# Moving the staging of step 2's input rows out of `h1` into `xT` and `pq`, with earlier reloads and a reordered end of the first pass

A Trainium2 kernel in raw Bass for eight cores, reviewed for correctness before it was run.

## The reference

~~~python
import numpy as np
import jax
import jax.numpy as jnp
def _softmax(x, axis=-1):
    return jax.nn.softmax(x, axis=axis)
def _gelu(x):
    return jax.nn.gelu(x, approximate=True)
def _silu(x):
    return jax.nn.silu(x)
def _sigmoid(x):
    return jax.nn.sigmoid(x)
def _layernorm(x, axis=-1, eps=1e-5):
    m = jnp.mean(x, axis=axis, keepdims=True)
    v = jnp.var(x, axis=axis, keepdims=True)
    return (x - m) / jnp.sqrt(v + eps)
def _scatter_add(tgt, idx, src, axis=0):
    return tgt.at[idx].add(src)
def _segment_sum(src, seg, n):
    return jax.ops.segment_sum(src, seg, n)
kernel_name = 'mk_recurrent_d1_jaxref_1024_ae3cca'
def setup_inputs(seed: int = 0):
    np.random.seed(seed)
    _w = jnp.asarray
    def _L0_attn_setup():
        import jax, jax.numpy as jnp
        import numpy as np
        B_SZ, L, H, P = (4, 4096, 1024, 1024)
        R_MIN, R_MAX, MAX_PHASE = (0.0, 1.0, 6.28)
        key = jax.random.key(seed)
        ks = jax.random.split(key, 8)
        inputs = jax.random.normal(ks[0], (B_SZ, L, H), dtype=jnp.float32)
        u1 = jax.random.uniform(ks[1], (P,))
        nu = -0.5 * jnp.log(u1 * (R_MAX ** 2 - R_MIN ** 2) + R_MIN ** 2)
        nu_log = jnp.log(nu)
        u2 = jax.random.uniform(ks[2], (P,))
        theta_log = jnp.log(MAX_PHASE * u2)
        B_re = jax.random.normal(ks[3], (P, H)) * jnp.sqrt(0.5 / P)
        B_im = jax.random.normal(ks[4], (P, H)) * jnp.sqrt(0.5 / P)
        C_re = jax.random.normal(ks[5], (H, P)) * jnp.sqrt(1.0 / H)
        C_im = jax.random.normal(ks[6], (H, P)) * jnp.sqrt(1.0 / H)
        D = jax.random.normal(ks[7], (H,))
        diag_lambda = jnp.exp(-jnp.exp(nu_log) + 1j * jnp.exp(theta_log))
        gamma_log = jnp.log(jnp.sqrt(1.0 - jnp.abs(diag_lambda) ** 2))
        return {'inputs': inputs, 'nu_log': nu_log.astype(jnp.float32), 'theta_log': theta_log.astype(jnp.float32), 'B_re': B_re.astype(jnp.float32), 'B_im': B_im.astype(jnp.float32), 'C_re': C_re.astype(jnp.float32), 'C_im': C_im.astype(jnp.float32), 'D': D.astype(jnp.float32), 'gamma_log': gamma_log.astype(jnp.float32)}
    _L0_attn_in = _L0_attn_setup()
    def _L0_ffn_setup():
        import jax, jax.numpy as jnp
        import numpy as np
        HIDDEN = 1024
        INTER = 4096
        key = jax.random.key(seed)
        k1, k2, k3, k4, k5 = jax.random.split(key, 5)
        hidden_states = jax.random.normal(k1, (4, 2048, HIDDEN), dtype=jnp.float32)
        W1 = jax.random.normal(k2, (HIDDEN, INTER), dtype=jnp.float32) * (1.0 / np.sqrt(HIDDEN))
        b1 = jax.random.normal(k3, (INTER,), dtype=jnp.float32) * 0.02
        W2 = jax.random.normal(k4, (INTER, HIDDEN), dtype=jnp.float32) * (1.0 / np.sqrt(INTER))
        b2 = jax.random.normal(k5, (HIDDEN,), dtype=jnp.float32) * 0.02
        return {'hidden_states': hidden_states, 'W1': W1, 'b1': b1, 'W2': W2, 'b2': b2}
    _L0_ffn_in = _L0_ffn_setup()
    _d = {
        "L0_attn_inputs": _L0_attn_in["inputs"],
        "L0_attn_nu_log": _L0_attn_in["nu_log"],
        "L0_attn_theta_log": _L0_attn_in["theta_log"],
        "L0_attn_B_re": _L0_attn_in["B_re"],
        "L0_attn_B_im": _L0_attn_in["B_im"],
        "L0_attn_C_re": _L0_attn_in["C_re"],
        "L0_attn_C_im": _L0_attn_in["C_im"],
        "L0_attn_D": _L0_attn_in["D"],
        "L0_attn_gamma_log": _L0_attn_in["gamma_log"],
        "L0_ffn_W1": _L0_ffn_in["W1"],
        "L0_ffn_b1": _L0_ffn_in["b1"],
        "L0_ffn_W2": _L0_ffn_in["W2"],
        "L0_ffn_b2": _L0_ffn_in["b2"],
    }
    _x0 = _d["L0_attn_inputs"]
    _d["L0_attn_inputs"] = jax.random.normal(jax.random.fold_in(jax.random.key(seed), 1), (8, 8192, 1024), dtype=_x0.dtype)
    del _x0
    return _d
def reference(L0_attn_inputs, L0_attn_nu_log, L0_attn_theta_log, L0_attn_B_re, L0_attn_B_im, L0_attn_C_re, L0_attn_C_im, L0_attn_D, L0_attn_gamma_log, L0_ffn_W1, L0_ffn_b1, L0_ffn_W2, L0_ffn_b2):
    def _L0_attn_ref(inputs, nu_log, theta_log, B_re, B_im, C_re, C_im, D, gamma_log):
        import jax, jax.numpy as jnp
        import numpy as np
        B_SZ, L, H, P = (4, 4096, 1024, 1024)
        R_MIN, R_MAX, MAX_PHASE = (0.0, 1.0, 6.28)
        batch_size, input_length, _ = inputs.shape
        Lambda = jnp.exp(-jnp.exp(nu_log) + 1j * jnp.exp(theta_log))
        Bmat = B_re + 1j * B_im
        Cmat = C_re + 1j * C_im
        gamma = jnp.exp(gamma_log)
        B_norm = Bmat * gamma[:, None]
        def apply_step(elem_i, elem_j):
            a_i, bu_i = elem_i
            a_j, bu_j = elem_j
            return (a_j * a_i, a_j * bu_i + bu_j)
        Ls = jnp.broadcast_to(Lambda, (batch_size, input_length, Lambda.shape[0]))
        Bu = jnp.einsum('ph,blh->blp', B_norm, inputs.astype(B_norm.dtype))
        _, xs = jax.lax.associative_scan(apply_step, (Ls, Bu), axis=1)
        Cx = jnp.einsum('hp,blp->blh', Cmat, xs).real
        Du = D * inputs
        return Cx + Du
    def _L0_ffn_ref(hidden_states, W1, b1, W2, b2):
        import jax, jax.numpy as jnp
        import numpy as np
        HIDDEN = 1024
        INTER = 4096
        h = jax.nn.relu(jnp.einsum('bsh,hi->bsi', hidden_states, W1) + b1)
        return jnp.einsum('bsi,ih->bsh', h, W2) + b2
    x = L0_attn_inputs
    xn = _layernorm(x, axis=-1)
    s = _L0_attn_ref(xn, L0_attn_nu_log, L0_attn_theta_log, L0_attn_B_re, L0_attn_B_im, L0_attn_C_re, L0_attn_C_im, L0_attn_D, L0_attn_gamma_log)
    g = _silu(_L0_ffn_ref(xn, L0_ffn_W1, L0_ffn_b1, L0_ffn_W2, L0_ffn_b2))
    x = x + s * g
    return x
~~~

## The kernel before

This version passed the check below.

~~~python
import numpy as np
from contextlib import ExitStack
import concourse.bass as bass
import concourse.mybir as mybir
from concourse.bass_utils import run_bass_kernel_spmd
F32 = mybir.dt.float32
BF16 = mybir.dt.bfloat16
AF = mybir.ActivationFunctionType
ALU = mybir.AluOpType
H = 1024
I = 4096
T = 8192
N = 512
NSTEP = T // N
CH = H // 128
CI = I // 128
TB = N // 128
EPS = 1e-5
PI = float(np.pi)
TWO_PI = float(2 * np.pi)
RND_M = 12582912.0
ORDER = []
for _i in range(4):
    ORDER += [("B", _i), ("W1", 2 * _i), ("W1", 2 * _i + 1)]
ORDER += [("W2", _i) for _i in range(8)] + [("C", _i) for _i in range(4)]
NCH = len(ORDER)
PLACE = {c: i for i, c in enumerate(ORDER)}
RING = 6
FIRST = 3
PASSES = NSTEP - 1
def build_program():
    nc = bass.Bass("TRN2", target_bir_lowering=False)
    x_d = nc.dram_tensor("x", [T, H], F32, kind="ExternalInput")
    w_d = nc.dram_tensor("w", [NCH, 128, 4096], F32, kind="ExternalInput")
    par_d = nc.dram_tensor("par", [128, 56], F32, kind="ExternalInput")
    dv_d = nc.dram_tensor("Dv", [H], F32, kind="ExternalInput")
    b2_d = nc.dram_tensor("b2", [H], F32, kind="ExternalInput")
    out_d = nc.dram_tensor("out", [T, H], F32, kind="ExternalOutput")
    wb_d = nc.dram_tensor("wb", [NCH, 128, 4096], BF16, kind="Internal")
    es = ExitStack()
    spot = [(nc.sbuf_base + 31) // 32 * 32]
    def sb(name, shape, dtype):
        at = spot[0]
        size = shape[1] * (4 if dtype == F32 else 2)
        spot[0] = (at + size + 31) // 32 * 32
        place[name] = at
        return nc.alloc_sbuf_tensor_at(name, shape, dtype, offset=at)
    def sb_over(name, shape, dtype, under, plus=0):
        return nc.alloc_sbuf_tensor_at(name, shape, dtype, offset=place[under] + plus)
    place = {}
    def sem(name):
        return es.enter_context(nc.semaphore(name))
    ring = [sb(f"ring{i}", [128, 4096], BF16) for i in range(RING)]
    cS = sb("cS", [128, CH * N], F32)
    sS = sb("sS", [128, CH * N], F32)
    pq = sb("pq", [128, 4 * N], F32)
    yy = sb("yy", [128, 2 * N], F32)
    xsr = sb("xsr", [128, CH * N], BF16)
    xsi = sb("xsi", [128, CH * N], BF16)
    h1 = sb("h1", [128, CI * N], BF16)
    xt = [sb(f"xt{i}", [128, TB * H], F32) for i in range(2)]
    h1B = sb_over("h1B", [128, CI * N], BF16, "xt0")
    ggA1 = sb_over("ggA1", [128, 2048], F32, "h1")
    x2 = sb_over("x2", [128, TB * H], F32, "h1", 8192)
    ggB1 = sb_over("ggB1", [128, 2048], F32, "h1", 24576)
    xn = sb("xn", [128, TB * H], BF16)
    xT = sb("xT", [128, CH * N], BF16)
    gg = sb("gg", [128, TB * 512], F32)
    xnB = sb_over("xnB", [128, TB * H], BF16, "gg")
    xTB, xsrB, xsiB = ring[3], ring[4], ring[5]
    ggB = sb_over("ggB", [128, 2048], F32, "ring3")
    d_rep = sb("d_rep", [128, H], F32)
    b2_rep = sb("b2_rep", [128, H], F32)
    par = sb("par_s", [128, 56], F32)
    ab = sb("ab", [128, 64], F32)
    st = sb("st", [128, 48], F32)
    carry = sb("carry", [128, 2 * CH], F32)
    lad = sb("lad", [128, 10 * 16], F32)
    tiny8 = sb("tiny8", [128, 8], F32)
    tiny = sb("tiny", [128, 2], F32)
    lnp = sb("lnp", [128, 24], F32)
    gmv = sb("gmv", [128, 24], F32)
    ident = sb("ident", [128, 128], BF16)
    PS = es.enter_context(nc.psum_tensor("PS", [128, 4096], F32))
    def bk(b, n=1):
        return PS[:, b * 512:(b + n) * 512]
    d_par = sem("d_par")
    d_rows = sem("d_rows")
    d_x0 = [sem(f"d_x0_{i}") for i in range(2 * TB)]
    d_x2 = sem("d_x2")
    d_again = [sem(f"d_again{i}") for i in range(2)]
    d_x = [sem(f"d_x{i}") for i in range(2)]
    d_cast = [sem(f"d_cast{i}") for i in range(FIRST)]
    d_w = [sem(f"d_w{i}") for i in range(RING)]
    d_keep = [sem(f"d_keep{i}") for i in range(FIRST)]
    d_xT = sem("d_xT")
    d_out = sem("d_out")
    d_outA = sem("d_outA")
    d_b0 = sem("d_b0")
    t_bu = sem("t_bu")
    t_w1 = sem("t_w1")
    t_w2c = sem("t_w2c")
    t_w2 = sem("t_w2")
    t_cre = sem("t_cre")
    t_c = sem("t_c")
    t_xT = sem("t_xT")
    a_tab = sem("a_tab")
    a_vv = sem("a_vv")
    a_h1 = sem("a_h1")
    a_sqrt = sem("a_sqrt")
    a_norm = sem("a_norm")
    a_xT = sem("a_xT")
    a_g = sem("a_g")
    v_seq = sem("v_seq")
    v_tab = sem("v_tab")
    v_eps = sem("v_eps")
    v_ln = sem("v_ln")
    v_u = sem("v_u")
    v_xs = sem("v_xs")
    v_f = sem("v_f")
    v_c = sem("v_c")
    v_out = sem("v_out")
    p_id = sem("p_id")
    nu, th, gam, b1 = par[:, 0:8], par[:, 8:16], par[:, 16:24], par[:, 24:56]
    r_tab = ab[:, 0:8]
    gam_t = ab[:, 8:16]
    c512 = ab[:, 16:24]
    sdp = ab[:, 32:48]
    def x_rows(k, tb):
        return bass.AP(x_d.ap().tensor, (k * N + tb * 128) * H, [[H, 128], [1, H]])
    def x_landed(k):
        return d_x[k % 2], 16 * TB * (k // 2)
    def out_rows(k, tb, first=0, last=H):
        return bass.AP(out_d.ap().tensor, (k * N + tb * 128) * H + first,
                       [[H, 128], [1, last - first]])
    def consumed(n):
        k, (kind, i) = n // NCH + 1, ORDER[n % NCH]
        if n < NCH:
            if kind == "B":
                return t_bu, 4 * i + 4
            if kind == "W1":
                return t_w1, 8 * i + 8
            if kind == "W2":
                if i % 4 < 3:
                    return t_w2c, 2 * (3 * (i // 4) + i % 4) + 2
                return t_w2, 8 * (i // 4) + 8
            if i % 2 == 0:
                return t_cre, i // 2 + 1
            return t_c, 8 * (i // 2) + 8
        if kind == "B":
            return t_bu, 8 * k + 2 * i + 2
        if kind == "W1":
            return t_w1, 32 * k + 4 * i + 4
        if kind == "W2":
            if i % 4 < 3:
                return t_w2c, 6 * k + 3 * (i // 4) + i % 4 + 1
            return t_w2, 8 * k + 4 * (i // 4) + 4
        return t_c, 8 * k + 4 * (i // 2) + 4
    def slot(n):
        return ring[n % (FIRST if n < NCH else RING)]
    def landed(n):
        if n < NCH:
            return d_cast[n % FIRST], 16 * (n // FIRST + 1)
        return d_w[n % RING], 16 * ((n - NCH) // RING + 1)
    def kept(c):
        return d_keep[c % FIRST], 16 * (c // FIRST + 1)
    def gate_at(j, h, tb):
        g = ((gg, ggB), (ggA1, ggB1))[h][j]
        return g[:, tb * 512:(tb + 1) * 512]
    def sync_program(eng):
        def copy_of(c):
            return bass.AP(wb_d.ap().tensor, c * 128 * 4096, [[4096, 128], [1, 4096]])
        def keep(c):
            eng.wait_ge(*landed(c))
            eng.dma_start(copy_of(c), slot(c)[:, :]).then_inc(d_keep[c % FIRST], 16)
        def slot_free(n):
            if n < NCH + FIRST:
                eng.wait_ge(*consumed(n - FIRST))
                eng.wait_ge(*kept(n - FIRST))
            elif n == NCH + 3:
                eng.wait_ge(v_out, 8)
            elif n < NCH + RING:
                eng.wait_ge(t_c, 16)
            else:
                eng.wait_ge(*consumed(n - RING))
        def transpose(k):
            eng.wait_ge(t_w1, 32 * k)
            for tb in range(TB):
                eng.wait_ge(a_norm, TB * k + tb + 1)
                eng.dma_start_transpose(
                    bass.AP(xT, tb * 128, [[CH * N, 128], [N, CH], [1, 128]]),
                    xn[:, tb * H:(tb + 1) * H]).then_inc(d_xT, 16)
        for tb in range(TB):
            eng.dma_start(xt[0][:, tb * H:(tb + 1) * H], x_rows(0, tb)).then_inc(d_x0[tb], 16)
        eng.wait_ge(d_b0, 16)
        for tb in range(TB):
            eng.dma_start(xt[1][:, tb * H:(tb + 1) * H], x_rows(1, tb)).then_inc(d_x0[TB + tb], 16)
        for c in range(NCH):
            if c == 21:
                eng.wait_ge(t_w2, 12)
                for tb in range(TB):
                    eng.dma_start(x2[:, tb * H:(tb + 1) * H], x_rows(2, tb)).then_inc(d_x2, 16)
            if c == 22:
                eng.wait_ge(t_w2, 16)
                for j in range(2):
                    for tb in range(TB):
                        eng.dma_start(xt[j][:, tb * H:(tb + 1) * H], x_rows(j, tb)
                                      ).then_inc(d_again[j], 16)
            if c == 23:
                transpose(2)
            keep(c)
        for n in range(NCH, NCH * PASSES):
            k, c = n // NCH + 1, n % NCH
            slot_free(n)
            if n < 2 * NCH:
                eng.wait_ge(*kept(c))
            eng.dma_start(ring[n % RING][:, :], copy_of(c)).then_inc(d_w[n % RING], 16)
            if c == 22 and k + 1 < NSTEP:
                transpose(k + 1)
            if k == 2 and c == 5:
                for tb in range(TB):
                    eng.wait_ge(v_out, 8 + tb + 1)
                    eng.dma_start(out_rows(0, tb), xt[0][:, tb * H:(tb + 1) * H]
                                  ).then_inc(d_outA, 16)
            if c in (6, 7):
                for tb in (2 * c - 12, 2 * c - 11):
                    eng.wait_ge(v_out, 8 * (k - 1) + 4 + tb + 1)
                    eng.dma_start(out_rows(k - 1, tb), xt[(k - 1) % 2][:, tb * H:(tb + 1) * H]
                                  ).then_inc(d_out, 16)
            if k == 2 and c == 8:
                eng.wait_ge(d_outA, 16 * TB)
                for tb in range(TB):
                    eng.dma_start(xt[0][:, tb * H:(tb + 1) * H], x_rows(2, tb)).then_inc(d_x[0], 16)
            if c in (9, 11, 13, 15) and k + 1 < NSTEP:
                eng.wait_ge(d_out, 16 * TB * (k - 1))
                tb = (c - 9) // 2
                eng.dma_start(xt[(k + 1) % 2][:, tb * H:(tb + 1) * H], x_rows(k + 1, tb)
                              ).then_inc(d_x[(k + 1) % 2], 16)
        k = NSTEP - 1
        for h in range(2):
            for tb in range(TB):
                eng.wait_ge(v_out, 8 * k + 4 * h + tb + 1)
                o = h * 512
                eng.dma_start(out_rows(k, tb, o, o + 512),
                              xt[k % 2][:, tb * H + o:tb * H + o + 512]).then_inc(d_out, 16)
        eng.wait_ge(d_rows, 32)
        eng.wait_ge(d_out, 16 * TB * NSTEP)
    def gpsimd_program(eng):
        eng.memset(pq[:, 0:128], 1.0).then_inc(p_id, 1)
        eng.wait_ge(p_id, 1)
        eng.affine_select(pq[:, 128:256], pq[:, 0:128], [[1, 128]], ALU.is_equal, 0.0,
                          base=0, channel_multiplier=-1).then_inc(p_id, 1)
        eng.wait_ge(d_x0[1], 16)
        for n in range(NCH):
            if n >= FIRST:
                eng.wait_ge(*consumed(n - FIRST))
                eng.wait_ge(*kept(n - FIRST))
            o = 0
            if n == 0:
                o = 2048
                eng.dma_start(ring[0][:, :o], bass.AP(w_d.ap().tensor, 0, [[4096, 128], [1, o]])
                              ).then_inc(d_b0, 16)
            eng.dma_start(slot(n)[:, o:],
                          bass.AP(w_d.ap().tensor, n * 128 * 4096 + o,
                                  [[4096, 128], [1, 4096 - o]])
                          ).then_inc(d_cast[n % FIRST], 16)
            if n == 4:
                for dst, src in ((d_rep, dv_d), (b2_rep, b2_d)):
                    eng.dma_start(dst[:, :], bass.AP(src.ap().tensor, 0, [[0, 128], [1, H]])
                                  ).then_inc(d_rows, 16)
    def tensor_program(eng):
        def chunk(k, kind, i):
            n = max(k - 1, 0) * NCH + PLACE[(kind, i)]
            eng.wait_ge(*landed(n))
            return slot(n)
        def transposes(j, c):
            if j == 1 or c >= 4:
                eng.wait_ge(a_xT, 8 * j + c - 3)
            src = (xn, xnB)[j]
            for tb in range(TB):
                inst = eng.matmul(bk(4 + c % 4)[:, tb * 128:(tb + 1) * 128],
                                  src[:, tb * H + c * 128:tb * H + (c + 1) * 128],
                                  ident[:, :], start=True, stop=True)
            inst.then_inc(t_xT, 1)
        def bu_two(j, i, w):
            x = (xT, xTB)[j]
            for mi in range(2):
                if (j, i, mi) == (0, 0, 0):
                    continue
                if i >= 1:
                    eng.wait_ge(a_h1, 8 * (2 * i - 1) + 4 * j + 2 * mi + 2)
                for comp in range(2):
                    for kc in range(CH):
                        if (j, i, mi, comp) == (1, 0, 0, 0):
                            eng.wait_ge(a_xT, 8 + min(CH, max(6, kc + 1)))
                        o = mi * 2048 + comp * 1024 + kc * 128
                        inst = eng.matmul(bk(4 * j + 2 * mi + comp), w[:, o:o + 128],
                                          x[:, kc * N:(kc + 1) * N],
                                          start=(kc == 0), stop=(kc == CH - 1))
                inst.then_inc(t_bu, 1)
        def w1_two(j, i, w):
            x = (xT, xTB)[j]
            for ml in range(4):
                if i % 2 == 0:
                    eng.wait_ge(a_vv, 2 * i + 2 * j + ml // 2 + 1)
                else:
                    eng.wait_ge(a_h1, 8 * (i - 1) + 4 * j + ml + 1)
                for kc in range(CH):
                    o = ml * 1024 + kc * 128
                    inst = eng.matmul(bk(4 * j + ml), w[:, o:o + 128],
                                      x[:, kc * N:(kc + 1) * N],
                                      start=(kc == 0), stop=(kc == CH - 1))
                inst.then_inc(t_w1, 1)
                if (j, i) == (0, 0) and ml in (1, 2):
                    eng.wait_ge(a_norm, 2 * TB)
                    for c in range(4 * ml - 4, 4 * ml):
                        transposes(1, c)
        def w2_two(j, i, w):
            hh = (h1, h1B)[j]
            q, h = i % 4, i // 4
            if h == 0:
                eng.wait_ge(a_h1, 8 * (2 * q + 1) + 4 * j + 4)
            for tb in range(TB):
                if i == 0:
                    eng.wait_ge(a_h1, 56 + 4 * j + tb + 1)
                if i == 4:
                    eng.wait_ge(v_f, 4 * j + tb + 1)
                for kl in range(8):
                    o = (q * 8 + kl) * N + tb * 128
                    inst = eng.matmul(bk(4 * j + tb), hh[:, o:o + 128], w[:, kl * 512:(kl + 1) * 512],
                                      start=(q == 0 and kl == 0), stop=(q == 3 and kl == 7),
                                      skip_group_check=True)
                if q == 3:
                    inst.then_inc(t_w2, 1)
            if q < 3:
                inst.then_inc(t_w2c, 1)
        def cx_two(j, i, w):
            comp, h = i % 2, i // 2
            xs = ((xsr, xsi), (xsrB, xsiB))[j][comp]
            for tb in range(TB):
                if i == 0:
                    eng.wait_ge(v_f, 8 + 4 * j + tb + 1)
                if i == 2:
                    eng.wait_ge(v_c, 4 * j + tb + 1)
                for pc in range(CH):
                    o = pc * N + tb * 128
                    inst = eng.matmul(bk(4 * j + tb), xs[:, o:o + 128], w[:, pc * 512:(pc + 1) * 512],
                                      start=(comp == 0 and pc == 0),
                                      stop=(comp == 1 and pc == CH - 1), skip_group_check=True)
                if comp == 1:
                    inst.then_inc(t_c, 1)
            if comp == 0 and j == 1:
                inst.then_inc(t_cre, 1)
        def first_pass():
            bu_first()
            eng.wait_ge(a_xT, 8)
            b, w = chunk(0, "B", 0), None
            bu_two(0, 0, b)
            w = chunk(0, "W1", 0)
            w1_two(0, 0, w)
            bu_two(1, 0, b)
            w1_two(1, 0, w)
            for kind, i in ORDER[2:]:
                w = chunk(0, kind, i)
                if (kind, i) == ("C", 0):
                    eng.wait_ge(v_xs, 16)
                for j in range(2):
                    if kind == "B":
                        bu_two(j, i, w)
                    elif kind == "W1":
                        w1_two(j, i, w)
                    elif kind == "W2":
                        w2_two(j, i, w)
                    else:
                        cx_two(j, i, w)
        def bu_first():
            eng.wait_ge(d_b0, 16)
            w = ring[0]
            for c in range(4):
                transposes(0, c)
            for kc in range(CH):
                eng.wait_ge(a_xT, kc + 1)
                for comp in range(2):
                    inst = eng.matmul(bk(comp), w[:, comp * 1024 + kc * 128:
                                                  comp * 1024 + kc * 128 + 128],
                                      xT[:, kc * N:(kc + 1) * N],
                                      start=(kc == 0), stop=(kc == CH - 1))
                if kc + 4 < CH:
                    transposes(0, kc + 4)
            inst.then_inc(t_bu, 1)
        def bu(k, i):
            w = chunk(k, "B", i)
            for mi in range(2):
                m = 2 * i + mi
                if m >= 2:
                    eng.wait_ge(a_vv, 8 * k + m - 1)
                else:
                    eng.wait_ge(v_c, 8 * (k - 1) + 2 * m + 2)
                for comp in range(2):
                    for kc in range(CH):
                        o = mi * 2048 + comp * 1024 + kc * 128
                        inst = eng.matmul(bk(2 * (m % 2) + comp), w[:, o:o + 128],
                                          xT[:, kc * N:(kc + 1) * N],
                                          start=(kc == 0), stop=(kc == CH - 1))
                inst.then_inc(t_bu, 1)
        def w1(k, i):
            w = chunk(k, "W1", i)
            for ml in range(4):
                mi = 4 * i + ml
                if mi >= 4:
                    eng.wait_ge(a_h1, 32 * k + mi - 3)
                else:
                    eng.wait_ge(v_c, 8 * (k - 1) + 4 + mi + 1)
                for kc in range(CH):
                    o = ml * 1024 + kc * 128
                    inst = eng.matmul(bk(4 + mi % 4), w[:, o:o + 128],
                                      xT[:, kc * N:(kc + 1) * N],
                                      start=(kc == 0), stop=(kc == CH - 1))
                inst.then_inc(t_w1, 1)
        def w2(k, i):
            w = chunk(k, "W2", i)
            q = i % 4
            if i < 4:
                eng.wait_ge(a_h1, 32 * k + 8 * q + 8)
            for tb in range(TB):
                for kl in range(8):
                    o = (q * 8 + kl) * N + tb * 128
                    inst = eng.matmul(bk(i - q + tb), h1[:, o:o + 128], w[:, kl * 512:(kl + 1) * 512],
                                      start=(q == 0 and kl == 0), stop=(q == 3 and kl == 7),
                                      skip_group_check=True)
                if q == 3:
                    inst.then_inc(t_w2, 1)
            if q < 3:
                inst.then_inc(t_w2c, 1)
        def cx(k, h):
            w = [chunk(k, "C", 2 * h), chunk(k, "C", 2 * h + 1)]
            for tb in range(TB):
                eng.wait_ge(v_f, 8 * k + 4 * h + tb + 1)
                for comp, xs in ((0, xsr), (1, xsi)):
                    for pc in range(CH):
                        o = pc * N + tb * 128
                        inst = eng.matmul(bk(4 * h + tb), xs[:, o:o + 128],
                                          w[comp][:, pc * 512:(pc + 1) * 512],
                                          start=(comp == 0 and pc == 0),
                                          stop=(comp == 1 and pc == CH - 1))
                inst.then_inc(t_c, 1)
        eng.wait_ge(v_tab, 1)
        eng.wait_ge(a_norm, TB)
        first_pass()
        for k in range(2, NSTEP):
            eng.wait_ge(d_xT, 16 * TB * (k - 1))
            for i in range(4):
                bu(k, i)
                w1(k, 2 * i)
                w1(k, 2 * i + 1)
            eng.wait_ge(a_vv, 8 * (k + 1))
            for i in range(8):
                w2(k, i)
            eng.wait_ge(v_xs, 8 * (k + 1))
            cx(k, 0)
            cx(k, 1)
    def scalar_program(eng):
        def ln_root(k):
            o = 8 * (k % 3)
            eng.wait_ge(v_eps, k + 2 * TB - 1)
            eng.activation(lnp[:, o:o + 4], lnp[:, o:o + 4], AF.Sqrt).then_inc(a_sqrt, 1)
        def norm(k):
            eng.wait_ge(v_ln, k + 2 * TB - 1)
            eng.wait_ge(v_u, 8 * k)
            if k > 2:
                eng.wait_ge(d_xT, 16 * TB * (k - 2))
            src = x2 if k == 2 else xt[k % 2]
            for tb in range(TB):
                o = 8 * (k % 3) + tb
                eng.activation(xn[:, tb * H:(tb + 1) * H], src[:, tb * H:(tb + 1) * H],
                               AF.Identity, scale=lnp[:, o:o + 1], bias=lnp[:, o + 4:o + 5]
                               ).then_inc(a_norm, 1)
        def first_root(b):
            o = 8 * (b // TB) + b % TB
            eng.wait_ge(v_eps, b + 1)
            eng.activation(lnp[:, o:o + 1], lnp[:, o:o + 1], AF.Sqrt).then_inc(a_sqrt, 1)
        def first_norm(b):
            j, tb = b // TB, b % TB
            o = 8 * j + tb
            eng.wait_ge(v_ln, b + 1)
            eng.activation((xn, xnB)[j][:, tb * H:(tb + 1) * H], xt[j][:, tb * H:(tb + 1) * H],
                           AF.Identity, scale=lnp[:, o:o + 1], bias=lnp[:, o + 4:o + 5]
                           ).then_inc(a_norm, 1)
        def evict_xT(j, c):
            eng.wait_ge(t_xT, 8 * j + c + 1)
            eng.activation((xT, xTB)[j][:, c * N:(c + 1) * N], bk(4 + c % 4), AF.Identity
                           ).then_inc(a_xT, 1)
        def evict_vv_two(j, m):
            eng.wait_ge(t_bu, 4 * (m // 2) + 2 * j + m % 2 + 1)
            if m >= 4:
                eng.wait_ge(v_u, 2 * (m - 4) + j + 1)
            v = (xn, xnB)[j][:, (m % 4) * 2 * N:(m % 4 + 1) * 2 * N]
            eng.activation(v, bk(4 * j + 2 * (m % 2), 2), AF.Identity,
                           scale=gam_t[:, m:m + 1]).then_inc(a_vv, 1)
        def evict_h1_two(j, i, ml):
            mi = 4 * i + ml
            eng.wait_ge(t_w1, 8 * i + 4 * j + ml + 1)
            eng.activation((h1, h1B)[j][:, mi * N:(mi + 1) * N], bk(4 * j + ml), AF.Relu,
                           bias=b1[:, mi:mi + 1]).then_inc(a_h1, 1)
        def gate_two(j, h):
            for tb in range(TB):
                g = gate_at(j, h, tb)
                eng.wait_ge(v_f, 8 * h + 4 * j + tb + 1)
                eng.activation(g, g, AF.Silu).then_inc(a_g, 1)
        def evict_vv(k, m):
            eng.wait_ge(t_bu, 8 * k + m + 1)
            eng.wait_ge(v_u, 8 * k + m - 3)
            v = xn[:, (m % 4) * 2 * N:(m % 4 + 1) * 2 * N]
            eng.activation(v, bk(2 * (m % 2), 2), AF.Identity,
                           scale=gam_t[:, m:m + 1]).then_inc(a_vv, 1)
        def evict_h1(k, mi):
            if k == 2 and mi in (0, 24):
                eng.wait_ge(v_out, 12 if mi == 0 else 16)
            eng.wait_ge(t_w1, 32 * k + mi + 1)
            eng.activation(h1[:, mi * N:(mi + 1) * N], bk(4 + mi % 4), AF.Relu,
                           bias=b1[:, mi:mi + 1]).then_inc(a_h1, 1)
        def gate(k, h):
            for tb in range(TB):
                eng.wait_ge(v_f, 8 * k + 4 * h + tb + 1)
                g = gg[:, tb * 512:(tb + 1) * 512]
                eng.activation(g, g, AF.Silu).then_inc(a_g, 1)
        eng.dma_start(par[:, :], par_d.ap()).then_inc(d_par, 16)
        eng.wait_ge(d_par, 16)
        eng.activation(nu, nu, AF.Exp).then_inc(a_tab, 1)
        eng.wait_ge(a_tab, 1)
        eng.activation(r_tab, nu, AF.Exp, scale=-1.0).then_inc(a_tab, 1)
        eng.activation(gam_t, gam, AF.Exp).then_inc(a_tab, 1)
        eng.activation(th, th, AF.Exp).then_inc(a_tab, 1)
        first_root(0)
        first_norm(0)
        first_root(1)
        first_root(2)
        first_norm(1)
        first_root(3)
        first_norm(2)
        first_norm(3)
        eng.wait_ge(v_tab, 3)
        eng.activation(lad[:, 8:16], ab[:, 48:56], AF.Sin).then_inc(a_tab, 1)
        eng.activation(lad[:, 0:8], ab[:, 56:64], AF.Sin).then_inc(a_tab, 1)
        for c in range(CH):
            evict_xT(0, c)
        first_root(4)
        first_norm(4)
        evict_vv_two(0, 0)
        first_root(5)
        first_norm(5)
        first_root(6)
        first_norm(6)
        evict_vv_two(0, 1)
        first_root(7)
        first_norm(7)
        evict_h1_two(0, 0, 0)
        evict_h1_two(0, 0, 1)
        for c in range(4):
            evict_xT(1, c)
        evict_h1_two(0, 0, 2)
        for c in range(4, CH):
            evict_xT(1, c)
        evict_h1_two(0, 0, 3)
        evict_vv_two(1, 0)
        evict_vv_two(1, 1)
        for ml in range(4):
            evict_h1_two(1, 0, ml)
        for kind, i in ORDER[2:12]:
            for j in range(2):
                if kind == "B":
                    evict_vv_two(j, 2 * i)
                    evict_vv_two(j, 2 * i + 1)
                else:
                    for ml in range(4):
                        evict_h1_two(j, i, ml)
        for h in range(2):
            for j in range(2):
                gate_two(j, h)
        ln_root(2)
        norm(2)
        for k in range(2, NSTEP):
            for i in range(4):
                evict_vv(k, 2 * i)
                evict_vv(k, 2 * i + 1)
                for ml in range(8):
                    evict_h1(k, 8 * i + ml)
            if k + 1 < NSTEP:
                ln_root(k + 1)
                norm(k + 1)
            gate(k, 0)
            gate(k, 1)
    def vector_program(eng):
        count = {}
        def mark(inst, sem_=v_seq):
            count[sem_.name] = count.get(sem_.name, 0) + 1
            inst.then_inc(sem_, 1)
            return sem_, count[sem_.name]
        def view(t, off, dims):
            return bass.AP(t, off, dims)
        def mv(k, tb):
            o = 8 * (k % 3) + 2 * tb
            return gmv[:, o:o + 2]
        def ln_stats(k):
            if k == 2:
                eng.wait_ge(d_x2, 16 * TB)
            else:
                eng.wait_ge(*x_landed(k))
            src = x2 if k == 2 else xt[k % 2]
            for tb in range(TB):
                for j in range(2):
                    done = mark(eng.bn_stats(st[:, tb * 12 + 6 * j:tb * 12 + 6 * j + 6],
                                             src[:, tb * H + 512 * j:tb * H + 512 * j + 512]))
            o = 8 * (k % 3)
            eng.wait_ge(*done)
            for tb in range(TB):
                agg = mark(eng.bn_aggr(mv(k, tb), st[:, tb * 12:tb * 12 + 12]))
            eng.wait_ge(*agg)
            mark(eng.tensor_scalar(lnp[:, o:o + 4], view(gmv, o + 1, [[24, 128], [2, 4]]), EPS, None,
                                   ALU.add), v_eps)
        def ln_finish(k):
            o = 8 * (k % 3)
            eng.wait_ge(a_sqrt, k + 2 * TB - 1)
            t = mark(eng.reciprocal(lnp[:, o:o + 4], lnp[:, o:o + 4]))
            eng.wait_ge(*t)
            mark(eng.scalar_tensor_tensor(lnp[:, o + 4:o + 8], view(gmv, o, [[24, 128], [2, 4]]),
                                          -1.0, lnp[:, o:o + 4], ALU.mult, ALU.mult), v_ln)
        def first_stats(b):
            j, tb = b // TB, b % TB
            o = 8 * j + tb
            eng.wait_ge(d_x0[b], 16)
            for half in range(2):
                t = mark(eng.bn_stats(st[:, tb * 12 + 6 * half:tb * 12 + 6 * half + 6],
                                      xt[j][:, tb * H + 512 * half:tb * H + 512 * half + 512]))
            eng.wait_ge(*t)
            t = mark(eng.bn_aggr(mv(j, tb), st[:, tb * 12:tb * 12 + 12]))
            eng.wait_ge(*t)
            mark(eng.tensor_scalar(lnp[:, o:o + 1], gmv[:, 8 * j + 2 * tb + 1:8 * j + 2 * tb + 2],
                                   EPS, None, ALU.add), v_eps)
        def first_finish(b):
            j, tb = b // TB, b % TB
            o = 8 * j + tb
            eng.wait_ge(a_sqrt, b + 1)
            t = mark(eng.reciprocal(lnp[:, o:o + 1], lnp[:, o:o + 1]))
            eng.wait_ge(*t)
            mark(eng.scalar_tensor_tensor(lnp[:, o + 4:o + 5],
                                          gmv[:, 8 * j + 2 * tb:8 * j + 2 * tb + 1],
                                          -1.0, lnp[:, o:o + 1], ALU.mult, ALU.mult), v_ln)
        def angles():
            wrap = ab[:, 48:56]
            cw = ab[:, 56:64]
            rnd = tiny8[:, :]
            eng.wait_ge(a_tab, 4)
            t = mark(eng.tensor_scalar(rnd, th, 1.0 / TWO_PI, None, ALU.mult))
            eng.wait_ge(*t)
            t = mark(eng.tensor_scalar(rnd, rnd, RND_M, -RND_M, ALU.add, ALU.add))
            eng.wait_ge(*t)
            t = mark(eng.scalar_tensor_tensor(wrap, rnd, -TWO_PI, th, ALU.mult, ALU.add), v_tab)
            eng.wait_ge(*t)
            t = mark(eng.tensor_scalar(cw, wrap, PI / 2, None, ALU.add))
            eng.wait_ge(*t)
            t = mark(eng.tensor_scalar(rnd, cw, 1.0 / TWO_PI, None, ALU.mult))
            eng.wait_ge(*t)
            t = mark(eng.tensor_scalar(rnd, rnd, RND_M, -RND_M, ALU.add, ALU.add))
            eng.wait_ge(*t)
            mark(eng.scalar_tensor_tensor(cw, rnd, -TWO_PI, cw, ALU.mult, ALU.add), v_tab)
        def double(lv, first, rows):
            n = 1 << lv
            def seg(tab, at):
                return view(tab, first * N + at, [[CH * N, 128], [N, rows], [1, n]])
            def each(off):
                return view(lad, lv * 16 + off + first, [[160, 128], [1, rows], [0, n]])
            ta = view(pq, 0, [[4 * N, 128], [n, rows], [1, n]])
            tb_ = view(pq, 2 * N, [[4 * N, 128], [n, rows], [1, n]])
            mark(eng.tensor_tensor(ta, seg(sS, 0), each(8), ALU.mult))
            mark(eng.tensor_tensor(tb_, seg(cS, 0), each(8), ALU.mult))
            t = mark(eng.tensor_tensor(seg(cS, n), seg(cS, 0), each(0), ALU.mult))
            u = mark(eng.tensor_tensor(seg(sS, n), seg(sS, 0), each(0), ALU.mult))
            eng.wait_ge(*t)
            mark(eng.tensor_tensor(seg(cS, n), seg(cS, n), ta, ALU.subtract))
            eng.wait_ge(*u)
            t = mark(eng.tensor_tensor(seg(sS, n), seg(sS, n), tb_, ALU.add))
            eng.wait_ge(*t)
        def ladder():
            mark(eng.memset(view(cS, 0, [[CH * N, 128], [N, CH]]), 1.0))
            t = mark(eng.memset(view(sS, 0, [[CH * N, 128], [N, CH]]), 0.0))
            mark(eng.memset(carry[:, :], 0.0))
            eng.wait_ge(a_tab, 6)
            for lv in range(9):
                c, s = lad[:, lv * 16:lv * 16 + 8], lad[:, lv * 16 + 8:lv * 16 + 16]
                o = lv * 16 + 16
                eng.wait_ge(*t)
                mark(eng.tensor_tensor(st[:, 0:8], c, c, ALU.mult))
                mark(eng.tensor_tensor(st[:, 8:16], s, s, ALU.mult))
                t = mark(eng.tensor_tensor(st[:, 16:24], c, s, ALU.mult))
                eng.wait_ge(*t)
                mark(eng.tensor_tensor(lad[:, o:o + 8], st[:, 0:8], st[:, 8:16], ALU.subtract))
                t = mark(eng.tensor_scalar(lad[:, o + 8:o + 16], st[:, 16:24], 2.0, None,
                                           ALU.mult))
            eng.wait_ge(*t)
        def tables():
            for lv in range(6):
                double(lv, 0, CH)
            mark(eng.tensor_copy(c512, lad[:, 144:152]))
            mark(eng.tensor_scalar(view(ab, 32, [[64, 128], [2, 8]]), lad[:, 152:160], -1.0, None,
                                   ALU.mult))
            mark(eng.tensor_copy(view(ab, 33, [[64, 128], [2, 8]]), lad[:, 152:160]))
        def tables_high(first):
            for lv in range(6, 9):
                double(lv, first, 4)
        P1, P2 = pq[:, 0:2 * N], pq[:, 2 * N:4 * N]
        def state(k, m):
            u = (m % 4) * 2 * N
            vv, sr, si = (xnB, xsrB, xsiB) if k == 1 else (xn, xsr, xsi)
            us = view(vv, u + N, [[TB * H, 128], [-N, 2], [1, N]])
            cc = view(cS, m * N, [[CH * N, 128], [0, 2], [1, N]])
            ss = view(sS, m * N, [[CH * N, 128], [0, 2], [1, N]])
            p1 = view(pq, 0, [[4 * N, 128], [N, 2], [1, N]])
            p2 = view(pq, 2 * N, [[4 * N, 128], [N, 2], [1, N]])
            y3 = view(yy, 0, [[2 * N, 128], [N, 2], [1, N]])
            ys = view(yy, N, [[2 * N, 128], [-N, 2], [1, N]])
            u3 = view(vv, u, [[TB * H, 128], [N, 2], [1, N]])
            eng.wait_ge(a_vv, 8 * k + m + 1 if k >= 2 else 4 * (m // 2) + 2 * k + m % 2 + 1)
            mark(eng.tensor_tensor(p1, u3, cc, ALU.mult))
            t = mark(eng.tensor_tensor(p2, us, ss, ALU.mult), v_u)
            eng.wait_ge(*t)
            tr = mark(eng.tensor_tensor(P1[:, 0:N], P1[:, 0:N], P2[:, 0:N], ALU.add))
            ti = mark(eng.tensor_tensor(P1[:, N:], P1[:, N:], P2[:, N:], ALU.subtract))
            for j, t in ((0, tr), (1, ti)):
                w = P1[:, j * N:(j + 1) * N]
                rb, wb = bass.broadcast_tensor_aps(r_tab[:, m:m + 1], w)
                eng.wait_ge(*t)
                y = mark(eng.tensor_tensor_scan(yy[:, j * N:(j + 1) * N], rb, wb,
                                                carry[:, 2 * m + j:2 * m + j + 1],
                                                ALU.mult, ALU.add))
            eng.wait_ge(*y)
            e = view(yy, N - 1, [[2 * N, 128], [N, 2]])
            e_s = view(yy, 2 * N - 1, [[2 * N, 128], [-N, 2]])
            t = mark(eng.tensor_tensor(tiny[:, :], e_s, sdp[:, 2 * m:2 * m + 2], ALU.mult))
            q = mark(eng.tensor_tensor(p1, y3, cc, ALU.mult))
            eng.wait_ge(*t)
            mark(eng.scalar_tensor_tensor(carry[:, 2 * m:2 * m + 2], e, c512[:, m:m + 1], tiny[:, :],
                                          ALU.mult, ALU.add))
            q = mark(eng.tensor_tensor(p2, ys, ss, ALU.mult))
            eng.wait_ge(*q)
            if m == 0 and k >= 2:
                eng.wait_ge(t_c, 8 * k)
            mark(eng.tensor_tensor(sr[:, m * N:(m + 1) * N], P1[:, 0:N], P2[:, 0:N], ALU.subtract))
            t = mark(eng.scalar_tensor_tensor(si[:, m * N:(m + 1) * N], P1[:, N:], -1.0, P2[:, N:],
                                              ALU.mult, ALU.subtract), v_xs)
            eng.wait_ge(*t)
        def skipped(h, tb):
            if h == 1 and tb < 2:
                return yy[:, tb * 512:(tb + 1) * 512]
            b = tb - 2 * h
            return pq[:, b * 512:(b + 1) * 512]
        def skip(k, h, tb):
            o = tb * H + h * 512
            return mark(eng.scalar_tensor_tensor(skipped(h, tb) if k >= 2 else skipped(0, tb),
                                                 xt[k % 2][:, o:o + 512], mv(k, tb)[:, 0:1],
                                                 d_rep[:, h * 512:(h + 1) * 512],
                                                 ALU.subtract, ALU.mult))
        def gate_in(k, h, tb):
            eng.wait_ge(t_w2, 8 * k + 4 * h + tb + 1)
            mark(eng.tensor_tensor(gg[:, tb * 512:(tb + 1) * 512], bk(4 * h + tb),
                                   b2_rep[:, h * 512:(h + 1) * 512], ALU.add), v_f)
        def gate_in_two(j, h, tb):
            eng.wait_ge(t_w2, 8 * h + 4 * j + tb + 1)
            if h == 1 and j == 0:
                eng.wait_ge(t_w2, 12)
            mark(eng.tensor_tensor(gate_at(j, h, tb), bk(4 * j + tb),
                                   b2_rep[:, h * 512:(h + 1) * 512], ALU.add), v_f)
        def add_up(k, x, d, bank, g, tb, made):
            p = 8 * (k % 3) + tb
            t = mark(eng.scalar_tensor_tensor(d, d, lnp[:, p:p + 1], bank, ALU.mult, ALU.add), v_c)
            eng.wait_ge(*t)
            eng.wait_ge(a_g, made)
            t = mark(eng.tensor_tensor(d, d, g, ALU.mult))
            eng.wait_ge(*t)
            t = mark(eng.tensor_tensor(x, x, d, ALU.add), v_out)
            eng.wait_ge(*t)
        def combine(k, h, tb):
            o = tb * H + h * 512
            eng.wait_ge(t_c, 8 * k + 4 * h + tb + 1)
            add_up(k, xt[k % 2][:, o:o + 512], skipped(h, tb), bk(4 * h + tb),
                   gg[:, tb * 512:(tb + 1) * 512], tb, 8 * k + 4 * h + tb + 1)
        def combine_two(j, h, tb):
            o = tb * H + h * 512
            made = 8 * h + 4 * j + tb + 1
            eng.wait_ge(t_c, made)
            add_up(j, xt[j][:, o:o + 512], skipped(0, tb), bk(4 * j + tb), gate_at(j, h, tb),
                   tb, made)
        def first_pass():
            for m in range(CH):
                if m % 4 == 0:
                    tables_high(m)
                state(0, m)
                state(1, m)
            eng.wait_ge(d_rows, 32)
            for h in range(2):
                for j in range(2):
                    for tb in range(TB):
                        gate_in_two(j, h, tb)
            ln_stats(2)
            eng.wait_ge(d_again[0], 16 * TB)
            for tb in range(TB):
                t = skip(0, 0, tb)
            ln_finish(2)
            eng.wait_ge(*t)
            eng.wait_ge(d_again[1], 16 * TB)
            for j, h in ((0, 0), (1, 0), (0, 1), (1, 1)):
                for tb in range(TB):
                    combine_two(j, h, tb)
                    if (j, h) != (1, 1):
                        t = skip(1 - j, h + j, tb)
                eng.wait_ge(*t)
        eng.wait_ge(p_id, 2)
        mark(eng.tensor_copy(ident[:, :], pq[:, 128:256]), v_tab)
        first_stats(0)
        first_finish(0)
        first_stats(1)
        first_stats(2)
        first_finish(1)
        first_stats(3)
        first_finish(2)
        first_finish(3)
        angles()
        ladder()
        for b in range(TB, 2 * TB):
            first_stats(b)
            first_finish(b)
        tables()
        first_pass()
        for k in range(2, NSTEP):
            for m in range(CH):
                state(k, m)
            if k + 1 < NSTEP:
                ln_stats(k + 1)
            if k == 2:
                eng.wait_ge(*x_landed(2))
            for tb in range(TB):
                skip(k, 0, tb)
            for tb in range(2):
                t = skip(k, 1, tb)
            eng.wait_ge(*t)
            if k + 1 < NSTEP:
                ln_finish(k + 1)
            for tb in range(TB):
                gate_in(k, 0, tb)
            for tb in range(TB):
                combine(k, 0, tb)
                gate_in(k, 1, tb)
                if tb < 2:
                    t = skip(k, 1, tb + 2)
            eng.wait_ge(*t)
            for tb in range(TB):
                combine(k, 1, tb)
    gpsimd_program(nc.gpsimd)
    sync_program(nc.sync)
    scalar_program(nc.scalar)
    vector_program(nc.vector)
    tensor_program(nc.tensor)
    es.close()
    return nc
_CACHED = {}
def lay_out(B_re, B_im, C_re, C_im, W1, W2):
    b = np.stack([B_re, B_im]).reshape(2, 4, 2, 128, 8, 128).transpose(1, 5, 2, 0, 4, 3)
    b = b.reshape(4, 128, 4096)
    w1 = W1.reshape(8, 128, 8, 4, 128).transpose(2, 1, 3, 0, 4).reshape(8, 128, 4096)
    w2 = W2.reshape(4, 8, 128, 2, 512).transpose(3, 0, 2, 1, 4).reshape(8, 128, 4096)
    c = np.stack([C_re, C_im]).reshape(2, 2, 512, 8, 128).transpose(1, 0, 4, 3, 2)
    c = c.reshape(4, 128, 4096)
    of = {"B": b, "W1": w1, "W2": w2, "C": c}
    return np.ascontiguousarray(np.stack([of[kind][i] for kind, i in ORDER]))
def kernel(L0_attn_inputs, L0_attn_nu_log, L0_attn_theta_log, L0_attn_B_re,
           L0_attn_B_im, L0_attn_C_re, L0_attn_C_im, L0_attn_D,
           L0_attn_gamma_log, L0_ffn_W1, L0_ffn_b1, L0_ffn_W2, L0_ffn_b2):
    def f32(a):
        return np.ascontiguousarray(np.asarray(a, dtype=np.float32))
    x = f32(L0_attn_inputs)
    columns = [f32(a).reshape(-1, 128).T for a in
               (L0_attn_nu_log, L0_attn_theta_log, L0_attn_gamma_log, L0_ffn_b1)]
    common = dict(
        w=lay_out(f32(L0_attn_B_re), f32(L0_attn_B_im), f32(L0_attn_C_re),
                  f32(L0_attn_C_im), f32(L0_ffn_W1), f32(L0_ffn_W2)),
        par=np.ascontiguousarray(np.concatenate(columns, axis=1)),
        Dv=f32(L0_attn_D),
        b2=f32(L0_ffn_b2),
    )
    if "nc" not in _CACHED:
        _CACHED["nc"] = build_program()
    nc = _CACHED["nc"]
    in_maps = [dict(x=np.ascontiguousarray(x[c]), **common) for c in range(8)]
    res = run_bass_kernel_spmd(nc, in_maps, core_ids=list(range(8)))
    return np.stack([np.asarray(res.results[c]["out"]) for c in range(8)],
                    axis=0)
~~~

## The change

The rows of step 2 are staged in memory that falls free sooner: two row blocks over `xT` once the last W1 matmul is done, and two in `pq` once the last state is done. Layer norm of step 2 can then run while W2's second half is still on TensorE, and its transposes start one chunk earlier. The rows of steps 0 and 1 are reloaded a quarter at a time as W2 finishes with each part of `h1B`. The second-half gates move behind the norm on ScalarE and VectorE, and the second weight cast waits for early input rows.

~~~diff
--- before.py
+++ after.py
@@ -60,12 +60,12 @@
     h1 = sb("h1", [128, CI * N], BF16)
     xt = [sb(f"xt{i}", [128, TB * H], F32) for i in range(2)]
     h1B = sb_over("h1B", [128, CI * N], BF16, "xt0")
     ggA1 = sb_over("ggA1", [128, 2048], F32, "h1")
-    x2 = sb_over("x2", [128, TB * H], F32, "h1", 8192)
     ggB1 = sb_over("ggB1", [128, 2048], F32, "h1", 24576)
     xn = sb("xn", [128, TB * H], BF16)
     xT = sb("xT", [128, CH * N], BF16)
+    x2 = sb_over("x2", [128, 2 * H], F32, "xT")
     gg = sb("gg", [128, TB * 512], F32)
     xnB = sb_over("xnB", [128, TB * H], BF16, "gg")
     xTB, xsrB, xsiB = ring[3], ring[4], ring[5]
     ggB = sb_over("ggB", [128, 2048], F32, "ring3")
@@ -163,8 +163,10 @@
             return d_cast[n % FIRST], 16 * (n // FIRST + 1)
         return d_w[n % RING], 16 * ((n - NCH) // RING + 1)
     def kept(c):
         return d_keep[c % FIRST], 16 * (c // FIRST + 1)
+    def x2_at(tb):
+        return (x2, x2, pq, pq)[tb][:, tb % 2 * H:(tb % 2 + 1) * H]
     def gate_at(j, h, tb):
         g = ((gg, ggB), (ggA1, ggB1))[h][j]
         return g[:, tb * 512:(tb + 1) * 512]
     def sync_program(eng):
@@ -195,19 +197,23 @@
         eng.wait_ge(d_b0, 16)
         for tb in range(TB):
             eng.dma_start(xt[1][:, tb * H:(tb + 1) * H], x_rows(1, tb)).then_inc(d_x0[TB + tb], 16)
         for c in range(NCH):
-            if c == 21:
-                eng.wait_ge(t_w2, 12)
-                for tb in range(TB):
-                    eng.dma_start(x2[:, tb * H:(tb + 1) * H], x_rows(2, tb)).then_inc(d_x2, 16)
+            if c == 15:
+                eng.wait_ge(t_w1, 64)
+                for tb in range(2):
+                    eng.dma_start(x2_at(tb), x_rows(2, tb)).then_inc(d_x2, 16)
+            if c == 17:
+                eng.wait_ge(v_xs, 16)
+                for tb in range(2, TB):
+                    eng.dma_start(x2_at(tb), x_rows(2, tb)).then_inc(d_x2, 16)
+            if 19 <= c <= 22:
+                eng.wait_ge(*consumed(c - 3))
+                j = (c - 19) // 2
+                for tb in (2 * (c - 19) % 4, 2 * (c - 19) % 4 + 1):
+                    eng.dma_start(xt[j][:, tb * H:(tb + 1) * H], x_rows(j, tb)
+                                  ).then_inc(d_again[j], 16)
             if c == 22:
-                eng.wait_ge(t_w2, 16)
-                for j in range(2):
-                    for tb in range(TB):
-                        eng.dma_start(xt[j][:, tb * H:(tb + 1) * H], x_rows(j, tb)
-                                      ).then_inc(d_again[j], 16)
-            if c == 23:
                 transpose(2)
             keep(c)
         for n in range(NCH, NCH * PASSES):
             k, c = n // NCH + 1, n % NCH
@@ -254,8 +260,10 @@
         for n in range(NCH):
             if n >= FIRST:
                 eng.wait_ge(*consumed(n - FIRST))
                 eng.wait_ge(*kept(n - FIRST))
+            if n == 1:
+                eng.wait_ge(d_x0[TB + 1], 16)
             o = 0
             if n == 0:
                 o = 2048
                 eng.dma_start(ring[0][:, :o], bass.AP(w_d.ap().tensor, 0, [[4096, 128], [1, o]])
@@ -468,12 +476,12 @@
             eng.wait_ge(v_ln, k + 2 * TB - 1)
             eng.wait_ge(v_u, 8 * k)
             if k > 2:
                 eng.wait_ge(d_xT, 16 * TB * (k - 2))
-            src = x2 if k == 2 else xt[k % 2]
             for tb in range(TB):
                 o = 8 * (k % 3) + tb
-                eng.activation(xn[:, tb * H:(tb + 1) * H], src[:, tb * H:(tb + 1) * H],
+                src = x2_at(tb) if k == 2 else xt[k % 2][:, tb * H:(tb + 1) * H]
+                eng.activation(xn[:, tb * H:(tb + 1) * H], src,
                                AF.Identity, scale=lnp[:, o:o + 1], bias=lnp[:, o + 4:o + 5]
                                ).then_inc(a_norm, 1)
         def first_root(b):
             o = 8 * (b // TB) + b % TB
@@ -573,13 +581,14 @@
                     evict_vv_two(j, 2 * i + 1)
                 else:
                     for ml in range(4):
                         evict_h1_two(j, i, ml)
-        for h in range(2):
-            for j in range(2):
-                gate_two(j, h)
+        gate_two(0, 0)
+        gate_two(1, 0)
         ln_root(2)
         norm(2)
+        gate_two(0, 1)
+        gate_two(1, 1)
         for k in range(2, NSTEP):
             for i in range(4):
                 evict_vv(k, 2 * i)
                 evict_vv(k, 2 * i + 1)
@@ -605,13 +614,13 @@
             if k == 2:
                 eng.wait_ge(d_x2, 16 * TB)
             else:
                 eng.wait_ge(*x_landed(k))
-            src = x2 if k == 2 else xt[k % 2]
-            for tb in range(TB):
+            for tb in range(TB):
+                src = x2_at(tb) if k == 2 else xt[k % 2][:, tb * H:(tb + 1) * H]
                 for j in range(2):
                     done = mark(eng.bn_stats(st[:, tb * 12 + 6 * j:tb * 12 + 6 * j + 6],
-                                             src[:, tb * H + 512 * j:tb * H + 512 * j + 512]))
+                                             src[:, 512 * j:512 * j + 512]))
             o = 8 * (k % 3)
             eng.wait_ge(*done)
             for tb in range(TB):
                 agg = mark(eng.bn_aggr(mv(k, tb), st[:, tb * 12:tb * 12 + 12]))
@@ -796,18 +805,21 @@
                     tables_high(m)
                 state(0, m)
                 state(1, m)
             eng.wait_ge(d_rows, 32)
-            for h in range(2):
-                for j in range(2):
-                    for tb in range(TB):
-                        gate_in_two(j, h, tb)
+            for j in range(2):
+                for tb in range(TB):
+                    gate_in_two(j, 0, tb)
             ln_stats(2)
+            ln_finish(2)
+            eng.wait_ge(a_norm, 3 * TB)
             eng.wait_ge(d_again[0], 16 * TB)
             for tb in range(TB):
                 t = skip(0, 0, tb)
-            ln_finish(2)
-            eng.wait_ge(*t)
+            eng.wait_ge(*t)
+            for j in range(2):
+                for tb in range(TB):
+                    gate_in_two(j, 1, tb)
             eng.wait_ge(d_again[1], 16 * TB)
             for j, h in ((0, 0), (1, 0), (0, 1), (1, 1)):
                 for tb in range(TB):
                     combine_two(j, h, tb)
~~~

## The check

The check is the build for the chip, then a run in the instruction-level simulator with its race detector on. The run must end, and the outputs must be finite and agree with the reference within bounds. The ways it can end:

A. it passes
B. a data race: two accesses to the same memory (SBUF, PSUM or DRAM) that nothing orders, a PSUM bank conflict among them
C. a semaphore race: a wait that different increments can meet, or an increment or clear that is not ordered with a wait and can change what the wait sees
D. deadlock or hang: instructions wait on each other for ever, whether the build finds the cycle, the simulator stops, or the run times out
E. NaN or inf turns up in an output or on the way
F. wrong values: finite, but they differ from the reference by more than the check allows
G. a read of memory that was never written or still holds another tile's data, or an access out of bounds
H. the build refuses the kernel: no space, an operand or instruction that the hardware rules do not allow, or a check of the builder such as low-precision accumulation
I. the chip stops the program with an error

## The review, before the run

**Staging into `xT`, load side.** `x2` is now 8 KiB, exactly `xT`. The load at `c == 15` follows `eng.wait_ge(t_w1, 64)`. Eight W1 chunks times eight increments make 64, and B3 precedes the last of them on TensorE, so every read of `xT` is over. Safe.

**Staging into `pq`.** The load at `c == 17` follows `v_xs >= 16`, after the last state's reads of `P1` and `P2`. `skip(0, 0, tb)` writes `pq` again only after `eng.wait_ge(a_norm, 3 * TB)`. Eight first norms plus four make 12, so all four norm reads are covered. Safe.

**Staging into `xT`, release side. This place deserves the least trust.**
- `transpose(2)` is unchanged: for each `tb` it waits `a_norm >= TB * k + tb + 1`, so 9 for `tb = 0`.
- Its destination is `bass.AP(xT, tb * 128, [[CH * N, 128], [N, CH], [1, 128]])`. That is 128 columns in each of eight 512-column blocks, at bytes `c*1024` to `c*1024 + 255`, spread over the whole of `xT`.
- Blocks `c = 4..7` lie in bytes 4096 to 8191, which is `x2[:, H:2*H]`, the source of `norm(2)` for `tb = 1`.
- That activation is the one that raises `a_norm` to 10. A wait for 9 therefore lets the `tb = 0` transpose write under a ScalarE read.

Other orderings do not close it.
- Before the transposes SP waits `consumed(19)`, which is `t_w2 >= 16`.
- TensorE's W2 second half needs only `v_f` up to 8, and VectorE produces those before `ln_stats(2)`.
- `t_w1 >= 64`, the `keep` waits and the cast chain (`t_w2c`, `d_keep`) do not contain a later norm either.
- VectorE's wait for 12 guards `pq` and reaches SP through nothing before the transposes.

By time the norm probably ends first. W2's second half is 256 matmuls of about 0.21 µs, near 55 µs, while stats and norm take perhaps 20 µs. Values would then be right, but that margin is not an ordering. The old `x2` lay in `h1`, so the per-`tb` wait was enough there.

**VectorE reads of `x2`.** `bn_stats` precedes `v_eps` and `v_ln`, and ScalarE waits `v_ln >= 9`. Safe.

**Reload of `xt`.** W2 chunk `q` reads 8 KiB of `h1B`, which is two row blocks of `xt`.
- `c = 19, 20, 21` wait `t_w2c` 8, 10 and 12; `c = 22` waits `t_w2` 16.
- They load `xt[0]` blocks 0–1 and 2–3, then `xt[1]` blocks 0–1 and 2–3, matching `q = 0..3` for `j = 1`.
- Each `d_again[j]` reaches 64. Safe.

**Counts.** `d_x2` gets four loads, 64 in all. `a_g` and `v_f` keep their order: h 0 (j 0, 1), then h 1 (j 0, 1). `gate_in_two` for h 1 still waits `t_w2 >= 12` before it overwrites `h1`. Safe.

**Deadlock.**
- VectorE waits for the norm, which needs ScalarE's first eight gates (`v_f` 1–8) and `v_ln`; both come earlier.
- `d_again[0]` needs `t_w2c` 8 and 10, which do not need second-half gates.
- SP at 15, 17 and 19–22 has already issued the keeps that casts 11 to 19 need.
- GpSimd at `n == 1` waits `d_x0[5]`, which needs `d_b0` from `n == 0`. No cycle.

**PSUM.** W2 `i == 4` waits `v_f` per bank, and C waits `v_f` 9–16. Unchanged and safe.

**Build and numerics.** `x2` is placed after `xT` is known, slices are in range, and the arithmetic is unchanged.

A 22%, B 69%, C 2%, D 2%, E 1%, F 2%, G 1%, H 1%, I 0%.

Forecast: B.

## The result

The version failed with a data race.

~~~text
RaceCondition: Single-core race (core 0)
WRITE(xT_62) without proper synchronization with prior op READ(x2_63) which is Activation instruction #130, but this WRITE is only synchronized with Activation instructions through #129. The current op is SDMA packets on HWDGE queue of SP (qSPDynamicHW) engines 0,1,2,3,4,5,6,7,8,9,10,11,12,13,14,15 (#42 on engine 0).
Prior Instruction I-1563 : ACT Activation out=[dt.bfloat16@xn_61_set+1024:[[4096, 128], [1, 1024]]] in=[dt.float32@x2_63_set+1024:[[2048, 128], [1, 1024]], dt.float32@lnp_76_set+21:[[24, 128], [1, 1]], dt.float32@lnp_76_set+17:[[24, 128], [1, 1]], 0] func=ActivationFunctionType.Identity  update:S[a_norm]++1
Current Instruction I-226 :  SP DmaTransposeAnt out=[dt.bfloat16@xT_62_set:[[4096, 128], [512, 8], [1, 128]]] in=[dt.bfloat16@xn_61_set:[[4096, 128], [1, 1024]]] tile_src_rows=16 tile_src_cols=128  update:S[d_xT]+=16
~~~

## The repair

A later version passed the same check. Against the failing version:

~~~diff
--- before.py
+++ after.py
@@ -188,7 +188,7 @@
         def transpose(k):
             eng.wait_ge(t_w1, 32 * k)
             for tb in range(TB):
-                eng.wait_ge(a_norm, TB * k + tb + 1)
+                eng.wait_ge(a_norm, TB * k + (TB if k == 2 else tb + 1))
                 eng.dma_start_transpose(
                     bass.AP(xT, tb * 128, [[CH * N, 128], [N, CH], [1, 128]]),
                     xn[:, tb * H:(tb + 1) * H]).then_inc(d_xT, 16)
~~~

## Why

The fault is a buffer moved under the destination of a later DMA, while the wait in front of that DMA stayed as it was. The change places `x2 = sb_over("x2", [128, 2 * H], F32, "xT")`, so row blocks 0 and 1 of step 2 lie over the whole 8 KiB of `xT`. Block 1 is `x2[:, H:2*H]`, bytes 4096 to 8191.

`norm(2)` on ScalarE reads block 0, then block 1 from there, then blocks 2 and 3 from `pq`. Each activation raises `a_norm` by one. The first pass leaves `a_norm` at 8, so the four raise it to 9, 10, 11 and 12.

On SP, `transpose(2)` waits `eng.wait_ge(a_norm, TB * k + tb + 1)`, which is 9 for `tb = 0`. Its destination, `bass.AP(xT, tb * 128, [[CH * N, 128], [N, CH], [1, 128]])`, is not a quarter of `xT` but a strip in each of eight blocks. Block `c` is written at bytes `1024*c` to `1024*c + 255`. Blocks 4 to 7 fall inside row block 1 of `x2`, whose reader raises `a_norm` to 10. A wait for 9 does not cover it.

The message says this exactly:
- The prior activation reads `x2_63_set+1024` with scale at `lnp` column 17 and bias at 21. In `norm`, `o = 8 * (k % 3) + tb` gives 17 for `k = 2`, `tb = 1`.
- The write is the transpose with `xT` offset 0, so `tb = 0`. It is ordered after the activation just before that one and no further.

No other wait helps. At `c = 22` SP waits `consumed(19)`, which is `t_w2 >= 16`. W2's second half needs only `v_f` 1 to 8, and VectorE makes those before `ln_stats(2)`. VectorE's `eng.wait_ge(a_norm, 3 * TB)` protects `pq`. Through the second-half `v_f` it gates the C matmuls, and nothing SP waits for before the transposes depends on those.

Before the change `x2` lay in `h1`, which the transposes do not write. The per-`tb` wait had only to cover `xn`, block by block, and was enough.

The repair is one line: `(TB if k == 2 else tb + 1)`. All four transposes of step 2 now wait for `a_norm >= 12`, so both of ScalarE's reads of `x2` are complete before any of these transposes writes `xT`. This is a real ordering. It adds no cycle, since `norm(2)` skips the `d_xT` wait under `if k > 2`. For `k > 2` the source is `xt`, which shares no memory with `xT`, so the old wait stays.

Waiting for 10 in the `tb = 0` trip would by reading be enough, because blocks 2 and 3 are not in `xT` (not run). Moving `transpose(2)` back to `c == 23` would by reading not help: the casts up to chunk 22 depend on nothing later than `consumed(19)` (not run).

The rest of the change needed no repair, since it passed unaltered: the `pq` half, the quarter reloads of `xt`, the reordered gates, and GpSimd's new wait. The evidence does not settle which access would come first in time on a chip, or whether any value would have been wrong there.

## On a chip

It could do harm: the transpose could overwrite fp32 rows that ScalarE has yet to normalise, spoiling `xn` for block 1, and the Trainium skill's "Trainium Architecture — The Big Picture" calls unsynchronised access to the same memory a real hazard. Since SP also waits for the end of W2's second half, the read probably finishes first in most runs. That margin rests on the code and an estimate, and no chip run is shown.

## The review in hindsight

The review named the fault and chose its letter. The deciding step was to take the unchanged `transpose(2)` and test it against the new home of `x2`: it wrote out the destination pattern as strips "spread over the whole of `xT`", matched blocks 4 to 7 to the source of the `tb = 1` norm, and set the wait for 9 against the increment to 10. The message names the same two instructions.

It then tried the other waits that might have ordered the pair: `consumed(19)`, `t_w1`, the `keep` waits, the cast chain and VectorE's wait for 12. It found none through which the later norm reaches SP before the transposes. It also kept its timing estimate apart from the question of ordering, saying that the margin "is not an ordering". The areas it called safe passed unchanged in the repaired version. There is no real flaw to name.

## What to carry to other kernels

When a buffer is moved over another tensor, list every later writer of that tensor, the unchanged ones included, and check that each waits for the last read of the moved buffer. A wait that counts blocks is enough only if the write for block `tb` touches nothing that a later block still reads. Write out the bytes of a strided or transposed destination, because it can span the whole tensor on its first trip. Work that usually takes longer is not an ordering.
